# Fused q/k handling in the first stage: projection scale folded into the weights, both projections evacuated, split and squared by one instruction each, semaphores counted per chunk

A Trainium2 kernel in raw Bass, reviewed for correctness before it was run.

## The reference

~~~python
import numpy as np
import jax
import jax.numpy as jnp
def _softmax(x, axis=-1):
    return jax.nn.softmax(x, axis=axis)
def _gelu(x):
    return jax.nn.gelu(x, approximate=True)
def _silu(x):
    return jax.nn.silu(x)
def _sigmoid(x):
    return jax.nn.sigmoid(x)
def _layernorm(x, axis=-1, eps=1e-05):
    m = jnp.mean(x, axis=axis, keepdims=True)
    v = jnp.var(x, axis=axis, keepdims=True)
    return (x - m) / jnp.sqrt(v + eps)
def _scatter_add(tgt, idx, src, axis=0):
    return tgt.at[idx].add(src)
def _segment_sum(src, seg, n):
    return jax.ops.segment_sum(src, seg, n)
kernel_name = 'mk_vit_tower_d1_tok_img512_r4_cf2d34'
def setup_inputs(seed: int=0):
    np.random.seed(seed)
    _w = jnp.asarray
    def _rec_inputs():
        import jax
        import jax.numpy as jnp
        _rk = jax.random.key(seed)
        x = -0.00040386 + 0.999972 * jax.random.normal(jax.random.fold_in(_rk, 1), (4, 3, 224, 224), jnp.float32)
        return x
    x = _rec_inputs()
    def _L0_tok_setup():
        import jax, jax.numpy as jnp
        import numpy as np
        PATCH = 4
        EMBED = 128
        def _extract_patches(x):
            B, C, H, Wd = x.shape
            p = PATCH
            x = x.reshape(B, C, H // p, p, Wd // p, p)
            x = x.transpose(0, 2, 4, 1, 3, 5)
            return x.reshape(B, H // p * (Wd // p), C * p * p)
        key = jax.random.key(seed)
        k1, k2, k3, k4 = jax.random.split(key, 4)
        x = jax.random.normal(k1, (64, 3, 64, 64), dtype=jnp.float32)
        W = jax.random.normal(k2, (EMBED, PATCH * PATCH * 3), dtype=jnp.float32) * 0.1
        b = jax.random.normal(k3, (EMBED,), dtype=jnp.float32) * 0.1
        cls = jax.random.normal(k4, (1, 1, EMBED), dtype=jnp.float32)
        return {'x': x, 'W': W, 'b': b, 'cls': cls}
    _L0_tok_all = _L0_tok_setup()
    _L0_tok_in = {k: v for k, v in _L0_tok_all.items() if k in ('W', 'b', 'cls')}
    del _L0_tok_all
    def _L0_attn_setup():
        import jax, jax.numpy as jnp
        import numpy as np
        import math
        HIDDEN = 128
        NUM_HEADS = 8
        HEAD_DIM = HIDDEN // NUM_HEADS
        NUM_BUCKETS = 32
        MAX_DISTANCE = 128
        def _relative_position_bucket(rel_pos, bidirectional=True):
            num_buckets = NUM_BUCKETS
            ret = 0
            if bidirectional:
                num_buckets //= 2
                ret = (rel_pos > 0).astype(jnp.int32) * num_buckets
                rel_pos = jnp.abs(rel_pos)
            else:
                rel_pos = -jnp.minimum(rel_pos, 0)
            max_exact = num_buckets // 2
            is_small = rel_pos < max_exact
            safe = jnp.maximum(rel_pos, 1).astype(jnp.float32)
            val_if_large = max_exact + (jnp.log(safe / max_exact) / math.log(MAX_DISTANCE / max_exact) * (num_buckets - max_exact)).astype(jnp.int32)
            val_if_large = jnp.minimum(val_if_large, num_buckets - 1)
            return ret + jnp.where(is_small, rel_pos, val_if_large)
        key = jax.random.key(seed)
        ks = jax.random.split(key, 6)
        B, S = (4, 512)
        std = 1.0 / math.sqrt(HIDDEN)
        inp = {'x': jax.random.normal(ks[0], (B, S, HIDDEN), dtype=jnp.float32), 'Wq': jax.random.normal(ks[1], (HIDDEN, HIDDEN), dtype=jnp.float32) * std, 'Wk': jax.random.normal(ks[2], (HIDDEN, HIDDEN), dtype=jnp.float32) * std, 'Wv': jax.random.normal(ks[3], (HIDDEN, HIDDEN), dtype=jnp.float32) * std, 'Wo': jax.random.normal(ks[4], (HIDDEN, HIDDEN), dtype=jnp.float32) * std, 'bias_table': jax.random.normal(ks[5], (NUM_BUCKETS, NUM_HEADS), dtype=jnp.float32) * 0.02}
        return inp
    _L0_attn_all = _L0_attn_setup()
    _L0_attn_in = {k: v for k, v in _L0_attn_all.items() if k in ('Wq', 'Wk', 'Wv', 'Wo', 'bias_table')}
    del _L0_attn_all
    def _L0_ffn_setup():
        import jax, jax.numpy as jnp
        import numpy as np
        B, S, D = (32, 128, 128)
        E, H, O, K = (8, 512, 128, 2)
        key = jax.random.key(seed)
        ks = jax.random.split(key, 5)
        sc = lambda k, shape, scale: jax.random.normal(k, shape, jnp.float32) * scale
        return {'x': sc(ks[0], (B, S, D), 1.0), 'attn_w': sc(ks[1], (D, 1), 0.05), 'attn_b': jnp.zeros((1,), jnp.float32), 'gate_w': sc(ks[2], (D, E), 0.05), 'gate_b': jnp.zeros((E,), jnp.float32), 'w1': sc(ks[3], (E, D, H), 0.02), 'b1': jnp.zeros((E, H), jnp.float32), 'w2': sc(ks[4], (E, H, O), 0.02), 'b2': jnp.zeros((E, O), jnp.float32)}
    _L0_ffn_all = _L0_ffn_setup()
    _L0_ffn_in = {k: v for k, v in _L0_ffn_all.items() if k in ('attn_w', 'attn_b', 'gate_w', 'gate_b', 'w1', 'b1', 'w2', 'b2')}
    del _L0_ffn_all
    return {'x': x, 'L0_tok_W': _L0_tok_in['W'], 'L0_tok_b': _L0_tok_in['b'], 'L0_tok_cls': _L0_tok_in['cls'], 'L0_attn_Wq': _L0_attn_in['Wq'], 'L0_attn_Wk': _L0_attn_in['Wk'], 'L0_attn_Wv': _L0_attn_in['Wv'], 'L0_attn_Wo': _L0_attn_in['Wo'], 'L0_attn_bias_table': _L0_attn_in['bias_table'], 'L0_ffn_attn_w': _L0_ffn_in['attn_w'], 'L0_ffn_attn_b': _L0_ffn_in['attn_b'], 'L0_ffn_gate_w': _L0_ffn_in['gate_w'], 'L0_ffn_gate_b': _L0_ffn_in['gate_b'], 'L0_ffn_w1': _L0_ffn_in['w1'], 'L0_ffn_b1': _L0_ffn_in['b1'], 'L0_ffn_w2': _L0_ffn_in['w2'], 'L0_ffn_b2': _L0_ffn_in['b2']}
def reference(x, L0_tok_W, L0_tok_b, L0_tok_cls, L0_attn_Wq, L0_attn_Wk, L0_attn_Wv, L0_attn_Wo, L0_attn_bias_table, L0_ffn_attn_w, L0_ffn_attn_b, L0_ffn_gate_w, L0_ffn_gate_b, L0_ffn_w1, L0_ffn_b1, L0_ffn_w2, L0_ffn_b2):
    import jax
    import jax.numpy as jnp
    def _L0_tok_ref(x, W, b, cls):
        import jax, jax.numpy as jnp
        import numpy as np
        PATCH = 4
        EMBED = 128
        def _extract_patches(x):
            B, C, H, Wd = x.shape
            p = PATCH
            x = x.reshape(B, C, H // p, p, Wd // p, p)
            x = x.transpose(0, 2, 4, 1, 3, 5)
            return x.reshape(B, H // p * (Wd // p), C * p * p)
        patches = _extract_patches(x)
        emb = jnp.einsum('blk,ek->ble', patches, W) + b
        B = x.shape[0]
        cls_tok = jnp.broadcast_to(cls, (B, 1, EMBED))
        return jnp.concatenate([cls_tok, emb], axis=1)
    def _L0_attn_ref(x, Wq, Wk, Wv, Wo, bias_table):
        import jax, jax.numpy as jnp
        import numpy as np
        import math
        HIDDEN = 128
        NUM_HEADS = 8
        HEAD_DIM = HIDDEN // NUM_HEADS
        NUM_BUCKETS = 32
        MAX_DISTANCE = 128
        def _relative_position_bucket(rel_pos, bidirectional=True):
            num_buckets = NUM_BUCKETS
            ret = 0
            if bidirectional:
                num_buckets //= 2
                ret = (rel_pos > 0).astype(jnp.int32) * num_buckets
                rel_pos = jnp.abs(rel_pos)
            else:
                rel_pos = -jnp.minimum(rel_pos, 0)
            max_exact = num_buckets // 2
            is_small = rel_pos < max_exact
            safe = jnp.maximum(rel_pos, 1).astype(jnp.float32)
            val_if_large = max_exact + (jnp.log(safe / max_exact) / math.log(MAX_DISTANCE / max_exact) * (num_buckets - max_exact)).astype(jnp.int32)
            val_if_large = jnp.minimum(val_if_large, num_buckets - 1)
            return ret + jnp.where(is_small, rel_pos, val_if_large)
        B, S, _ = x.shape
        T = S
        scale = HEAD_DIM ** (-0.5)
        def split_heads(t, L):
            return t.reshape(B, L, NUM_HEADS, HEAD_DIM).transpose(0, 2, 1, 3)
        q = split_heads(x @ Wq, S)
        k = split_heads(x @ Wk, T)
        v = split_heads(x @ Wv, T)
        rel = jnp.arange(T, dtype=jnp.int32)[None, :] - jnp.arange(S, dtype=jnp.int32)[:, None]
        buckets = _relative_position_bucket(rel, bidirectional=True)
        pos_bias = bias_table[buckets]
        pos_bias = pos_bias.transpose(2, 0, 1)[None]
        attn = jnp.einsum('bhsd,bhtd->bhst', q, k) * scale + pos_bias
        attn = jax.nn.softmax(attn, axis=-1)
        out = jnp.einsum('bhst,bhtd->bhsd', attn, v)
        out = out.transpose(0, 2, 1, 3).reshape(B, S, HIDDEN)
        return out @ Wo
    def _L0_ffn_ref(x, attn_w, attn_b, gate_w, gate_b, w1, b1, w2, b2):
        import jax, jax.numpy as jnp
        import numpy as np
        B, S, D = (32, 128, 128)
        E, H, O, K = (8, 512, 128, 2)
        scores = x @ attn_w + attn_b
        aw = jax.nn.softmax(scores, axis=1)
        pooled = jnp.sum(x * aw, axis=1)
        gates = jax.nn.softmax(pooled @ gate_w + gate_b, axis=-1)
        _, idx = jax.lax.top_k(gates, K)
        mask = jnp.sum(jax.nn.one_hot(idx, E, dtype=gates.dtype), axis=-2)
        g = gates * mask
        g = g / (jnp.sum(g, axis=-1, keepdims=True) + 1e-09)
        h = jax.nn.gelu(jnp.einsum('bsd,edh->ebsh', x, w1) + b1[:, None, None, :], approximate=False)
        eo = jax.nn.gelu(jnp.einsum('ebsh,eho->ebso', h, w2) + b2[:, None, None, :], approximate=False)
        return jnp.einsum('ebso,be->bso', eo, g)
    h = _L0_tok_ref(x, L0_tok_W, L0_tok_b, L0_tok_cls)
    h = h + _L0_attn_ref(_layernorm(h, axis=-1), L0_attn_Wq, L0_attn_Wk, L0_attn_Wv, L0_attn_Wo, L0_attn_bias_table)
    h = h + _L0_ffn_ref(_layernorm(h, axis=-1), L0_ffn_attn_w, L0_ffn_attn_b, L0_ffn_gate_w, L0_ffn_gate_b, L0_ffn_w1, L0_ffn_b1, L0_ffn_w2, L0_ffn_b2)
    return h
_drawn_inputs = setup_inputs
def setup_inputs(seed=0):
    import zlib
    import numpy as np
    out = dict(_drawn_inputs(seed))
    spreads = {'L0_ffn_gate_b': (0.0, 0.8), 'L0_ffn_b1': (0.0, 0.694), 'L0_ffn_b2': (0.0, 0.1)}
    factors = {'L0_attn_bias_table': 64.0, 'L0_ffn_attn_w': 8.0}
    for name, (base, spread) in spreads.items():
        noise = np.random.default_rng([zlib.crc32(name.encode()), seed]).standard_normal(out[name].shape)
        drawn = base * np.exp(spread * noise) if base else spread * noise
        out[name] = jnp.asarray(drawn.astype(out[name].dtype))
    for name, factor in factors.items():
        out[name] = (out[name] * factor).astype(out[name].dtype)
    return out
~~~

## The kernel before

This version passed the check below.

Parts that the change does not touch are left out, as marked.

~~~python
from contextlib import ExitStack
import numpy as np
import concourse.bass as bass
from concourse import mybir
F32 = mybir.dt.float32
BF16 = mybir.dt.bfloat16
I32 = mybir.dt.int32
ALU = mybir.AluOpType
ACT = mybir.ActivationFunctionType
AX_X = mybir.AxisListType.X
P = 128
HEADS = 8
HD = P // HEADS
PATCH = 4
CH = 8
GROUP = 2
SBUFS = 3
PBUF = 6
LAG = SBUFS
BUCKETS = 32
REACH = 91
BAND = P + 2 * REACH
PAIRS = 96
ROWS = PAIRS + 6
EPS = 1e-5
SAFE = 24.0
# ... lines 27 to 40 left out
def sizes(B, S):
    T = S * S + 1
    W = -(-T // CH)
# ... lines 44 to 51 left out
    return groups + tail
def build(nc, B, S, d):
    T, W, TP, KT = sizes(B, S)
    LAST = T - (KT - 1) * P
    NBH = B * HEADS
    CHUNKS = B * CH
    NR = BAND + P - 1
    WIDE = KT * P + T
    E, H = 8, 512
    assert B % 2 == 0
    HS = H // P
    q_parts = nc.dram_tensor("q_parts", (3, B, P, TP), BF16, kind="Internal")
    k_parts = nc.dram_tensor("k_parts", (3, B, P, TP), BF16, kind="Internal")
    v_rows = nc.dram_tensor("v_rows", (B, P, KT, P), F32, kind="Internal")
    shift_rows = nc.dram_tensor("shift_rows", (NBH, 6, TP), BF16, kind="Internal")
    band_rows = nc.dram_tensor("band_rows", (HEADS, NR), F32, kind="Internal")
    band_tiles = nc.dram_tensor("band_tiles", (HEADS, P, BAND), F32, kind="Internal")
    wide_rows = nc.dram_tensor("wide_rows", (HEADS, WIDE), F32, kind="Internal")
    o_parts = nc.dram_tensor("o_parts", (NBH, CH, 32, W), F32, kind="Internal")
    top = ExitStack()
    with top:
        def sbuf(ctx, name, shape, dt=F32):
            return ctx.enter_context(nc.sbuf_tensor(name, shape, dt))
        def semaphore(ctx, name):
            return ctx.enter_context(nc.semaphore(name))
        to_prime = []
        def primed(ctx, name, start=1):
            s = semaphore(ctx, name)
            to_prime.append((s, start))
            return s
        def prime(pool):
            for s, start in to_prime:
                pool.sem_inc(s, start)
            to_prime.clear()
        ps = top.enter_context(nc.psum_tensor("ps", [P, 8, 512], F32))
# ... lines 87 to 91 left out
        with ctx:
# ... lines 93 to 119 left out
            s_load = semaphore(ctx, "s_load")
            s_x = semaphore(ctx, "s_x")
            s_set = semaphore(ctx, "s_set")
            s_h_mm = semaphore(ctx, "s_h_mm")
            s_h = primed(ctx, "s_h")
            s_xc_mm = semaphore(ctx, "s_xc_mm")
            s_wc = semaphore(ctx, "s_wc")
            s_hsel = semaphore(ctx, "s_hsel")
            s_n2 = semaphore(ctx, "s_n2")
            s_n2k = semaphore(ctx, "s_n2k")
            s_xc = primed(ctx, "s_xc")
            s_sq = semaphore(ctx, "s_sq")
            s_var = semaphore(ctx, "s_var")
            s_std = primed(ctx, "s_std")
            s_rstd = semaphore(ctx, "s_rstd")
            s_ln = primed(ctx, "s_ln")
            s_qk_mm = semaphore(ctx, "s_qk_mm")
            s_qk_sq = semaphore(ctx, "s_qk_sq")
            s_p0 = semaphore(ctx, "s_p0")
            s_rest = primed(ctx, "s_rest")
            s_p1 = semaphore(ctx, "s_p1")
# ... lines 141 to 147 left out
            s_band_mm = semaphore(ctx, "s_band_mm")
            s_band = semaphore(ctx, "s_band")
            s_right = semaphore(ctx, "s_right")
            s_shift = semaphore(ctx, "s_shift")
            s_zero = semaphore(ctx, "s_zero")
            s_init_out = semaphore(ctx, "s_init_out")
            s_chain = semaphore(ctx, "s_chain")
            s_fl = semaphore(ctx, "s_fl")
            s_fl_mm = semaphore(ctx, "s_fl_mm")
            H_PS, XC_PS, VAR_PS, Q_PS, NORM_PS, V_PS = 0, 1, 2, 3, 5, 6
            VG = -(-KT // 4)
# ... lines 159 to 161 left out
            STEPS = CH + 3
            blk = ctx.enter_context(nc.Block())
            @blk.sync
            def _(sp):
# ... lines 166 to 175 left out
                sp.wait_ge(s_init_out, 16)
                sp.dma_start(band_tiles.ap(), bass.AP(band_rows, P - 1, [[NR, HEADS], [-1, P], [1, BAND]])).then_inc(s_init_out, 16)
                sp.wait_ge(s_shift, 3)
                sp.wait_ge(s_zero, 1)
                for b in range(B):
                    sp.dma_start(shift_rows.ap()[b * HEADS:(b + 1) * HEADS], shift_sb[:]).then_inc(s_init_out, 16)
                with sp.Fori(0, B) as b:
                    for c in range(CH):
                        sp.wait_ge(s_zero, 1)
                        sp.wait_ge(s_p2, at(b * 2 * CH + 2 * c + 2))
                        for j, dst in ((0, q_parts), (1, k_parts)):
                            sp.dma_start(dst.ap()[:, bass.ds(b, 1), :, c * W:(c + 1) * W].rearrange("r b p w -> p (b r) w"),
                                         parts[:, c % 2, j]).then_inc(s_parts_out[c % 2], 16)
                    sp.wait_ge(s_zero, 1)
                    sp.wait_ge(s_v, at(b * VG + VG))
                    sp.dma_start(v_rows.ap()[bass.ds(b, 1), :, 0:KT - 1].rearrange("b p k f -> p (b k) f"),
                                 v_sb[:, 0:KT - 1]).then_inc(s_v_out, 16)
                    sp.dma_start(v_rows.ap()[bass.ds(b, 1), 0:LAST, KT - 1].rearrange("b p f -> p (b f)"),
                                 v_sb[0:LAST, KT - 1]).then_inc(s_v_out, 16)
# ... lines 195 to 197 left out
                sp.wait_ge(s_v_out, at(32 * B))
                for i in range(2):
                    sp.wait_ge(s_parts_out[i], at(CHUNKS * 16))
            @blk.tensor
            def _(pe):
                pe.wait_ge(s_load, 16 * 9)
                nc.tensor.matmul(ps[0:HEADS, V_PS, 0:NR], table[:], pick[:], start=True, stop=True).then_inc(s_band_mm, 1)
                pe.wait_ge(s_set, 4)
                pe.wait_ge(s_wc, 3)
                pe.wait_ge(s_hsel, 1)
                pe.wait_ge(s_x, 32 * B)
                pe.wait_ge(s_band, 1)
                with pe.Fori(0, B) as b:
                    n0 = b * CH
                    for s in range(STEPS):
                        c = s - 1
                        if 0 <= c < CH:
                            pe.wait_ge(s_sq, n0 + c + 1)
                            pe.wait_ge(s_std, at(n0 + c))
                            nc.tensor.matmul(ps[:, VAR_PS, 0:W], mean_w[:], sq[:, c % 2], start=True, stop=True).then_inc(s_var, 1)
                        c = s - 2
                        if 0 <= c < CH:
                            pe.wait_ge(s_ln, at(n0 + c + 1))
                            pe.wait_ge(s_rest, at((n0 + c) * 2))
                            for j, w in ((0, wq), (1, wk)):
                                nc.tensor.matmul(ps[:, Q_PS + j, 0:W], w[:], ln[:, c * W:(c + 1) * W],
                                                 start=True, stop=True).then_inc(s_qk_mm, 1)
                        if s < CH:
                            x = xt[:, bass.ds(b, 1), s * W:(s + 1) * W]
                            pe.wait_ge(s_xc, at(n0 + s))
                            pe.wait_ge(s_h, at(n0 + s))
                            nc.tensor.matmul(ps[:, XC_PS, 0:W], w_cen[:], x, start=True, stop=True).then_inc(s_xc_mm, 1)
                            nc.tensor.matmul(ps[:, H_PS, 0:W], w_emb[:], x, start=True, stop=True).then_inc(s_h_mm, 1)
                        for g, grp in enumerate(v_groups):
                            if v_step[g] != s:
                                continue
                            pe.wait_ge(s_v, at(b * VG + max(g - 1, 0)))
                            for i, t in enumerate(grp):
                                n = min(P, T - t * P)
                                last = nc.tensor.matmul(ps[0:n, V_PS + g % 2, i * P:(i + 1) * P], ln[:, t * P:t * P + n], wv[:],
                                                        start=True, stop=True)
                            last.then_inc(s_v_mm, 1)
                        c = s - 3
                        if 0 <= c < CH:
                            pe.wait_ge(s_qk_sq, (n0 + c + 1) * 2)
                            pe.wait_ge(s_norm, at(n0 + c))
                            for j in range(2):
                                last = nc.tensor.matmul(ps[32 * j:32 * j + 32, NORM_PS, 0:W], hsel_b[:], qk_sq[:, c % 2, j],
                                                        start=True, stop=True, tile_position=(0, 32 * j))
                            last.then_inc(s_norm_mm, 1)
                pe.wait_ge(s_fl, 1)
                nc.tensor.matmul(ps[0:1, NORM_PS, 0:1], fl[:, 3:4], mean_w[0:HEADS, 0:1], start=True, stop=True).then_inc(s_fl_mm, 1)
            @blk.scalar
            def _(act):
                act.wait_ge(s_set, 4)
                with act.Fori(0, B) as b:
                    n0 = b * CH
                    for s in range(STEPS):
                        c = s - 1
                        if 0 <= c < CH:
                            act.wait_ge(s_var, n0 + c + 1)
                            act.wait_ge(s_ln, at(n0 + max(c - 1, 0)))
                            nc.scalar.activation(std[:, c % 2], ps[:, VAR_PS, 0:W], ACT.Sqrt, bias=eps_t[:, 0:1]).then_inc(s_std, 1)
                        c = s - 2
                        if 0 <= c < CH:
                            act.wait_ge(s_parts_out[c % 2], at(b * (CH * 16) + (c // 2) * 32))
                            act.wait_ge(s_norm_mm, at(n0 + max(c - 1, 0)))
                            for j, scale in ((0, HD ** -0.5), (1, 1.0)):
                                act.wait_ge(s_qk_mm, (n0 + c) * 2 + j + 1)
                                nc.scalar.activation(qk_sq[:, c % 2, j], ps[:, Q_PS + j, 0:W], ACT.Square, scale=scale).then_inc(s_qk_sq, 1)
                                nc.scalar.mul(parts[:, c % 2, j, 0], ps[:, Q_PS + j, 0:W], scale).then_inc(s_p0, 1)
                        if s < CH:
                            act.wait_ge(s_xc_mm, n0 + s + 1)
                            if s >= 2:
                                act.wait_ge(s_var, n0 + s - 1)
                            nc.scalar.activation(sq[:, s % 2], ps[:, XC_PS, 0:W], ACT.Square).then_inc(s_sq, 1)
                            act.wait_ge(s_ln, at(n0 + max(s - 1, 0)))
                            nc.scalar.copy(xc[:, s % 2], ps[:, XC_PS, 0:W]).then_inc(s_xc, 1)
                            act.wait_ge(s_h_mm, n0 + s + 1)
                            nc.scalar.copy(h_all[:, bass.ds(b, 1), s * W:(s + 1) * W], ps[:, H_PS:H_PS + 1, 0:W]).then_inc(s_h, 1)
                        for g, grp in enumerate(v_groups):
                            if v_step[g] != s:
# ... lines 280 to 286 left out
                            if full:
                                last = nc.scalar.copy(v_sb[:, full[0]:full[-1] + 1],
                                                      ps[:, V_PS + g % 2, 0:len(full) * P].rearrange("p (t f) -> p t f", f=P))
                            last.then_inc(s_v, 1)
            @blk.gpsimd
            def _(pool):
                prime(pool)
                nc.gpsimd.memset(xt[0:48, :, T:TP], 0.0).then_inc(s_set, 1)
                nc.gpsimd.memset(xt[0:48, :, 0:1], 0.0).then_inc(s_set, 1)
                nc.gpsimd.memset(mean_w[:], 1.0 / P).then_inc(s_set, 1)
                nc.gpsimd.memset(eps_t[:], EPS).then_inc(s_set, 1)
                nc.gpsimd.memset(shift_sb[:, 0:3], 0.0).then_inc(s_zero, 1)
                with pool.Fori(0, B) as b:
                    n0 = b * CH
                    for s in range(STEPS):
                        c = s - 1
                        if 0 <= c < CH:
                            pool.wait_ge(s_rstd, n0 + c + 1)
                            if c == 0:
                                pool.wait_ge(s_v_mm, at(b * VG))
                            nc.gpsimd.tensor_tensor(ln[:, c * W:(c + 1) * W], xc[:, c % 2], std[:, c % 2], ALU.mult).then_inc(s_ln, 1)
                        c = s - 2
                        if 0 <= c < CH:
                            for j in range(2):
                                pool.wait_ge(s_p1, (n0 + c) * 2 + j + 1)
                                nc.gpsimd.tensor_tensor(parts[:, c % 2, j, 2], rest[:, c % 2, j], parts[:, c % 2, j, 1],
                                                        ALU.subtract).then_inc(s_p2, 1)
            @blk.vector
            def _(dve):
                dve.wait_ge(s_load, 16 * 9)
                nc.vector.reduce_sum(w_mean[:, 0:1], w_emb[:], AX_X).then_inc(s_wc, 1)
                nc.vector.tensor_copy(hsel_b[:], hsel[:]).then_inc(s_hsel, 1)
                dve.wait_ge(s_wc, 1)
                nc.vector.tensor_scalar(w_mean[:, 1:2], w_mean[:, 0:1], 1.0 / P, None, ALU.mult).then_inc(s_wc, 1)
                dve.wait_ge(s_wc, 2)
                nc.vector.tensor_scalar(w_cen[:], w_emb[:], w_mean[:, 1:2], None, ALU.subtract).then_inc(s_wc, 1)
                dve.wait_ge(s_band_mm, 1)
                nc.vector.tensor_copy(band_sb[:], ps[0:HEADS, V_PS, 0:NR]).then_inc(s_band, 1)
                dve.wait_ge(s_band, 1)
                src = band_sb[:, 0:1]
                for i in range(3):
                    nc.vector.tensor_copy(shift_sb[:, 3 + i], src.to_broadcast([HEADS, TP])).then_inc(s_shift, 1)
                    dve.wait_ge(s_shift, i + 1)
                    nc.vector.tensor_tensor(right_sb[:, i:i + 1], src, shift_sb[:, 3 + i, 0:1], ALU.subtract).then_inc(s_right, 1)
                    dve.wait_ge(s_right, i + 1)
                    src = right_sb[:, i:i + 1]
                with dve.Fori(0, B) as b:
                    n0 = b * CH
                    for s in range(STEPS):
                        c = s - 1
                        if 0 <= c < CH:
                            dve.wait_ge(s_std, at(n0 + c + 1))
                            nc.vector.reciprocal(std[:, c % 2], std[:, c % 2]).then_inc(s_rstd, 1)
                        c = s - 2
                        if 0 <= c < CH:
                            for j, scale in ((0, HD ** -0.5), (1, 1.0)):
                                dve.wait_ge(s_p0, (n0 + c) * 2 + j + 1)
                                dve.wait_ge(s_p2, at((n0 + max(c - 2, 0)) * 2 + (j + 1) * (c >= 2)))
                                nc.vector.scalar_tensor_tensor(rest[:, c % 2, j], ps[:, Q_PS + j, 0:W], scale, parts[:, c % 2, j, 0],
                                                               ALU.mult, ALU.subtract).then_inc(s_rest, 1)
                                dve.wait_ge(s_rest, at((n0 + c) * 2 + j + 1))
                                nc.vector.tensor_copy(parts[:, c % 2, j, 1], rest[:, c % 2, j]).then_inc(s_p1, 1)
                        c = s - 3
                        if 0 <= c < CH:
                            dve.wait_ge(s_norm_mm, at(n0 + c + 1))
                            nc.vector.reduce_max(norms[:, bass.ds(b * CH + c, 1)], ps[0:64, NORM_PS, 0:W], AX_X).then_inc(s_norm, 1)
                dve.wait_ge(s_norm, at(CHUNKS))
                nc.vector.tensor_reduce(n2[:], norms[:].rearrange("h (b c) -> h b c", b=B), AX_X, ALU.max).then_inc(s_n2, 1)
                dve.wait_ge(s_n2k, 16)
                nc.vector.tensor_tensor(n2p[:], n2[0:HEADS], n2k[:], ALU.mult).then_inc(s_chain, 1)
                dve.wait_ge(s_chain, 1)
                nc.vector.reduce_max(fl[:, 0:1], n2p[:], AX_X).then_inc(s_chain, 1)
                nc.vector.tensor_reduce(fl[:, 1:2], band_sb[:], AX_X, ALU.max, apply_absolute_value=True).then_inc(s_chain, 1)
                dve.wait_ge(s_chain, 3)
                nc.vector.tensor_scalar(fl[:, 2:3], fl[:, 0:1], SAFE * SAFE, None, ALU.is_gt).then_inc(s_chain, 1)
                dve.wait_ge(s_chain, 4)
                nc.vector.scalar_tensor_tensor(fl[:, 3:4], fl[:, 1:2], SAFE, fl[:, 2:3], ALU.is_gt, ALU.add).then_inc(s_fl, 1)
                dve.wait_ge(s_fl_mm, 1)
                nc.vector.tensor_scalar(flag_i[:], ps[0:1, NORM_PS, 0:1], float(P), None, ALU.mult).then_inc(s_chain, 1)
                dve.wait_ge(s_chain, 5)
        ctx = ExitStack()
        with ctx:
# ... lines 369 to 379 left out
            s_const = semaphore(ctx, "g_const")
            s_pad = semaphore(ctx, "g_pad")
            s_wide_mm = semaphore(ctx, "g_wide_mm")
            s_wide = semaphore(ctx, "g_wide")
            s_wide_out = semaphore(ctx, "g_wide_out")
            s_in = semaphore(ctx, "g_in")
            s_bias = semaphore(ctx, "g_bias")
            s_mm = semaphore(ctx, "g_mm")
            s_add = semaphore(ctx, "g_add")
            s_max = primed(ctx, "g_max")
            s_row = semaphore(ctx, "g_row")
            s_left = semaphore(ctx, "g_left")
            s_neg = semaphore(ctx, "g_neg")
# ... lines 393 to 396 left out
            def _(sp):
                flag = sp.value_load(flag_i[0:1, 0:1], min_val=0, max_val=2 * HEADS)
                with sp.If(flag > 0):
# ... lines 400 to 405 left out
                    with sp.Fori(0, NBH) as n:
# ... lines 407 to 409 left out
                        for m in (3, 2, 1):
                            q_src = bass.AP(q_parts, n * (HD * TP), [[plane, m], [TP, HD], [1, TP]])
                            k_src = bass.AP(k_parts, n * (HD * TP) + (3 - m) * plane, [[0, m], [TP, HD], [1, TP]])
                            sp.dma_start(qg[row:row + m * HD, 0:TP], q_src).then_inc(s_in, 16)
                            sp.dma_start(kg[row:row + m * HD], k_src).then_inc(s_in, 16)
                            row += m * HD
                        with sp.Fori(0, KT) as qt:
# ... lines 417 to 421 left out
                        for part in range(3):
                            off = n * (6 * TP) + part * TP
                            sp.dma_start(bass.AP(shift_rows, off, [[1, P], [P, KT - 1], [1, 1]]), neg_parts[:, part, 0:KT - 1].unsqueeze(2),
                                         allow_slow_non_contiguous=True).then_inc(s_neg_out, 16)
                            sp.dma_start(bass.AP(shift_rows, off + (KT - 1) * P, [[1, LAST], [1, 1]]), neg_parts[0:LAST, part, KT - 1:KT],
                                         allow_slow_non_contiguous=True).then_inc(s_neg_out, 16)
                    sp.wait_ge(s_neg_out, at(96 * NBH))
            @blk.gpsimd
            def _(pool):
                prime(pool)
                flag = pool.value_load(flag_i[0:1, 0:1], min_val=0, max_val=2 * HEADS)
                with pool.If(flag > 0):
                    nc.gpsimd.memset(qg[:, TP:KT * P], 0.0).then_inc(s_pad, 1)
            @blk.tensor
            def _(pe):
                flag = pe.value_load(flag_i[0:1, 0:1], min_val=0, max_val=2 * HEADS)
                with pe.If(flag > 0):
                    pe.wait_ge(s_const, 32)
                    for j, (a, z) in enumerate(wide_cuts):
                        if j >= 8:
                            pe.wait_ge(s_wide, j - 7)
                        nc.tensor.matmul(ps[0:HEADS, j % 8, 0:z - a], table_g[:], pick_w[:, a:z], start=True, stop=True).then_inc(s_wide_mm, 1)
                    pe.wait_ge(s_wide, len(wide_cuts))
                    pe.wait_ge(s_pad, 1)
                    with pe.Fori(0, NBH) as n:
                        with pe.Fori(0, KT) as qt:
                            pe.wait_ge(s_in, (n + 1) * 96)
                            pe.wait_ge(s_max, at((n * KT + qt) * CH))
                            for c in range(CH):
                                nc.tensor.matmul(ps[:, c, 0:W], qg[:, bass.ds(qt * P, P)], kg[:, c * W:(c + 1) * W],
                                                 start=True, stop=True).then_inc(s_mm, 1)
            @blk.scalar
            def _(act):
                pass
            @blk.vector
            def _(dve):
                flag = dve.value_load(flag_i[0:1, 0:1], min_val=0, max_val=2 * HEADS)
                with dve.If(flag > 0):
# ... lines 460 to 462 left out
                    with dve.Fori(0, NBH) as n:
                        with dve.Fori(0, KT) as qt:
                            u0 = (n * KT + qt) * CH
                            dve.wait_ge(s_bias, (n * KT + qt + 1) * 16)
                            for c in range(CH):
                                keys = min(W, T - c * W)
                                last_key = T - 1 - c * W
                                dve.wait_ge(s_mm, u0 + c + 1)
                                dve.wait_ge(s_max, at(u0 + max(c - 1, 0)))
                                backwards = bass.AP(bias_q, last_key, [[T, P], [-1, keys]])
                                nc.vector.tensor_tensor(biased[:, c % 2, 0:keys], ps[:, c, 0:keys], backwards, ALU.add).then_inc(s_add, 1)
# ... lines 474 to 478 left out
                        dve.wait_ge(s_neg_out, at(n * 96))
                        nc.vector.tensor_scalar(left[:, 0], row_max[:], -1.0, None, ALU.mult).then_inc(s_left, 1)
                        for part in range(3):
                            dve.wait_ge(s_left, n * 3 + part + 1)
                            nc.vector.tensor_copy(neg_parts[:, part], left[:, part % 2]).then_inc(s_neg, 1)
                            dve.wait_ge(s_neg, n * 3 + part + 1)
                            if part < 2:
                                nc.vector.tensor_tensor(left[:, (part + 1) % 2], left[:, part % 2], neg_parts[:, part], ALU.subtract).then_inc(s_left, 1)
        ctx = ExitStack()
        with ctx:
# ... lines 489 to 496 left out
            s_init = semaphore(ctx, "s_init")
            s_ld = [semaphore(ctx, f"s_ld{i}") for i in range(2)]
            s_score = semaphore(ctx, "s_score")
            s_first = semaphore(ctx, "s_first")
            s_band2 = semaphore(ctx, "s_band2")
# ... lines 502 to 504 left out
            s_vld = [semaphore(ctx, f"s_vld{i}") for i in range(2)]
            s_shuf = semaphore(ctx, "s_shuf")
            s_inv = semaphore(ctx, "s_inv")
# ... lines 508 to 510 left out
            NG = len(groups)
            assert NG % PBUF == 0 and NG % SBUFS == 0
            O_PS = 6
            NLD = 8
            PIECES = 8
# ... lines 516 to 526 left out
            NBG = len(banded)
# ... lines 528 to 535 left out
            def _(sp):
                plane = B * P * TP
                def load_head(n, par):
                    row = 0
                    for m in (3, 2, 1):
                        q_src = bass.AP(q_parts, n * (HD * TP), [[plane, m], [TP, HD], [1, TP]])
                        k_src = bass.AP(k_parts, n * (HD * TP) + (3 - m) * plane, [[0, m], [TP, HD], [1, TP]])
                        sp.dma_start(qa[row:row + m * HD, par], q_src).then_inc(s_ld[par], 16)
                        sp.dma_start(ka[row:row + m * HD, par], k_src).then_inc(s_ld[par], 16)
                        row += m * HD
                    sp.dma_start(qa[PAIRS:ROWS, par], shift_rows.ap()[bass.ds(n, 1)].rearrange("n r t -> (n r) t")).then_inc(s_ld[par], 16)
                    sp.dma_start(toep[:, par], band_tiles.ap()[bass.ds(n % HEADS, 1)].rearrange("h p n -> p (h n)")).then_inc(s_ld[par], 16)
                    v_src = v_rows.ap()[bass.ds(n // HEADS, 1), :, :, bass.ds((n % HEADS) * HD, HD)].rearrange("b p k f -> p (b k) f")
                    sp.dma_start(va[:, par, 0:KT - 1, 0:HD], v_src[:, 0:KT - 1]).then_inc(s_vld[par], 16)
                    sp.dma_start(va[0:LAST, par, KT - 1, 0:HD], v_src[0:LAST, KT - 1]).then_inc(s_vld[par], 16)
                def store_head(n):
                    sp.wait_ge(s_init, 2)
# ... lines 553 to 567 left out
            @blk.gpsimd
            def _(pool):
                prime(pool)
                nc.gpsimd.memset(ka[PAIRS:P], 1.0).then_inc(s_init, 1)
                pool.wait_ge(s_init, 1)
                nc.gpsimd.memset(va[:, :, :, HD:32], 1.0).then_inc(s_init, 1)
                with pool.Fori(0, NBH) as n:
                    pool.wait_ge(s_init, 2)
                    pool.wait_ge(s_inv, (n + 1) * PIECES)
                    pool.wait_ge(s_o_out, at(32 * n))
                    nc.gpsimd.tensor_tensor(o_norm[:].rearrange("p b w -> p (b w)"), o_sb[:], inv[:], ALU.mult).then_inc(s_norm_o, 1)
            @blk.tensor
            def _(pe):
                pe.wait_ge(s_init, 2)
                def scores(k, par, g):
# ... lines 583 to 586 left out
                    for i in order(g):
# ... lines 588 to 598 left out
                        if g in banded and len(groups[g]) > 1 and i == order(g)[0]:
                            last.then_inc(s_first, 1)
                    last.then_inc(s_score, 1)
                def values(k, par, g):
                    n0 = (2 * k + par) * NG
# ... lines 604 to 609 left out
                    for i, (kt, c) in enumerate(groups[g]):
                        keys = min(P, T - kt * P)
                        quad = 32 * (c % 4)
                        last = nc.tensor.matmul(ps[quad:quad + 32, O_PS + c // 4, 0:W], va[0:keys, par, kt], pr[0:keys, g % PBUF, i],
                                                start=(kt == 0), stop=(kt == KT - 1), tile_position=(0, quad))
                    last.then_inc(s_pv, 1)
                    return last
                def pair(k, last):
                    steps = [(k, par, g) for par in range(2) for g in range(NG)]
                    ahead = steps[LAG:] + ([] if last else [(k + 1, 0, g) for g in range(LAG)])
# ... lines 620 to 646 left out
            def _(dve):
                def bias(k, par, some):
                    for g in some:
# ... lines 650 to 652 left out
                        for i, a, z, t in band_parts(g):
# ... lines 654 to 658 left out
                            last = nc.vector.tensor_tensor(out, out, toep[0:keys, par, t:t + z - a], ALU.add)
                        last.then_inc(s_band2, 1)
                early = [g for g in banded if g < LAG]
                late = banded[len(early):]
                pauses = [i for i, g in enumerate(late) if g + 1 not in late][:PIECES + 1]
                def finish(k, par, following):
# ... lines 665 to 672 left out
                    def piece(j):
                        if j == 0:
                            nc.vector.stream_shuffle(inv[:], o_sb[:], [HD + i % HD for i in range(32)]).then_inc(s_shuf, 1)
                            dve.wait_ge(s_shuf, n + 1)
                        else:
# ... lines 678 to 698 left out
        ABUFS = 4
        ctx = ExitStack()
        with ctx:
# ... lines 702 to 725 left out
            s_w = semaphore(ctx, "s3_w")
            s_set = semaphore(ctx, "s3_set")
            s_in = [semaphore(ctx, f"s3_in{i}") for i in range(ABUFS)]
            s_y = primed(ctx, "s3_y")
            s_h2 = primed(ctx, "s3_h2")
            s_mean = semaphore(ctx, "s3_mean")
            s_xc = primed(ctx, "s3_xc")
            s_sq = semaphore(ctx, "s3_sq")
            s_var_mm = semaphore(ctx, "s3_var_mm")
            s_var = primed(ctx, "s3_var")
            s_sc_mm = semaphore(ctx, "s3_sc_mm")
            s_sc = primed(ctx, "s3_sc")
            s_std = semaphore(ctx, "s3_std")
            s_rstd = semaphore(ctx, "s3_rstd")
            s_ln = primed(ctx, "s3_ln")
            s_nmx = semaphore(ctx, "s3_nmx")
            s_e = semaphore(ctx, "s3_e")
            s_pooled = primed(ctx, "s3_pooled")
            s_lg_mm = semaphore(ctx, "s3_lg_mm")
            s_lg = semaphore(ctx, "s3_lg")
            s_ge = semaphore(ctx, "s3_ge")
            s_idx = semaphore(ctx, "s3_idx")
            s_ew = semaphore(ctx, "s3_ew")
            s_chain = semaphore(ctx, "s3_chain")
            s_rank = semaphore(ctx, "s3_rank")
            s_gsc = semaphore(ctx, "s3_gsc")
            s_hid_mm = semaphore(ctx, "s3_hid_mm")
            s_hid = primed(ctx, "s3_hid")
            s_eo_mm = semaphore(ctx, "s3_eo_mm")
            s_eo = primed(ctx, "s3_eo")
            s_acc = primed(ctx, "s3_acc")
            s_out = semaphore(ctx, "s3_out")
            Y_PS, MEAN_PS, VAR_PS, EO_PS, HID_PS = 0, 1, 2, 3, 4
            UNITS = [(c, e) for c in range(CH) for e in range(2)]
            NU = len(UNITS)
            CHAIN, RANK = 13, 6
            SLOTS = NU
            EARLY = 5
            HALF = CH // 2
            SQRT = {HALF + 3: 0, CH + 3: 1}
            LN = {HALF + 4 + i: [i] for i in range(HALF)}
            LN.update({CH + 4: [HALF, HALF + 1], CH + 5: [HALF + 2, HALF + 3]})
            SC = {s + 1: cs for s, cs in LN.items()}
            MAX_SLOT, POOL_SLOT, GATE_SLOT = CH + 6, CH + 7, CH + 9
            GATING = GATE_SLOT + 1
# ... lines 771 to 798 left out
            def _(sp):
# ... lines 800 to 803 left out
                def load_attention(b, c):
                    sp.wait_ge(s_set, 2)
                    sp.wait_ge(s_y, at(b * CH + max(c - ABUFS + 1, 0)))
                    head = CH * 32 * W
                    src = bass.AP(o_parts, b * (HEADS * head) + c * 32 * W, [[head, HEADS], [W, HD], [1, W]])
# ... lines 809 to 834 left out
            @blk.gpsimd
            def _(pool):
                prime(pool)
                nc.gpsimd.iota(iota8[:], [[E, 2], [1, E]], base=0, channel_multiplier=0,
                               allow_small_or_imprecise_dtypes=True).then_inc(s_set, 1)
                with pool.Fori(0, B) as b:
                    for c in range(CH):
                        pool.wait_ge(s_set, 2)
                        pool.wait_ge(s_acc, at(b * NU + 2 * c + 2))
                        n = min(W, T - c * W)
                        pool.dma_start(d["out"][bass.ds(b, 1), :, c * W:c * W + n].rearrange("b p w -> p (b w)"),
                                       h_all[:, bass.ds(b, 1), c * W:c * W + n].rearrange("p b w -> p (b w)")).then_inc(s_out, 16)
                pool.wait_ge(s_out, 16 * CHUNKS)
            @blk.tensor
            def _(pe):
                pe.wait_ge(s_w, 16 * 5)
                pe.wait_ge(s_set, 2)
                def gating(b, s):
                    n0 = b * CH
                    c = s - 3
                    if 0 <= c < CH:
                        pe.wait_ge(s_sq, n0 + c + 1)
                        pe.wait_ge(s_var, at(n0 + c))
                        if c == 0 and not (isinstance(b, int) and b == 0):
                            pe.wait_ge(s_lg, b)
                        nc.tensor.matmul(ps[:, VAR_PS, 0:W], mean_w[:], sq[:, c % 2], start=True, stop=True).then_inc(s_var_mm, 1)
                    c = s - 1
                    if 0 <= c < CH:
# ... lines 863 to 866 left out
                        nc.tensor.matmul(ps[:, MEAN_PS, 0:W], mean_w[:], h_all[:, bass.ds(b, 1), c * W:(c + 1) * W],
                                         start=True, stop=True).then_inc(s_mean, 1)
                    for c in SC.get(s, []):
                        pe.wait_ge(s_ln, at(n0 + c + 1))
# ... lines 871 to 877 left out
                        nc.tensor.matmul(ps[:, bank:bank + 1, 0:W], pool_wr[:], ln_all[:, bass.ds(b, 1), c * W:(c + 1) * W],
                                         start=True, stop=True).then_inc(s_sc_mm, 1)
                    if s < CH:
                        pe.wait_ge(s_in[s % ABUFS], b * (CH // ABUFS * 16) + (s // ABUFS + 1) * 16)
                        pe.wait_ge(s_h2, at(n0 + s))
                        if s == 0:
                            pe.wait_ge(s_sc, at(n0))
                        nc.tensor.matmul(ps[:, Y_PS, 0:W], wo[:], att[:, s % ABUFS], start=True, stop=True).then_inc(s_y, 1)
                    if s == GATE_SLOT:
                        pe.wait_ge(s_pooled, at(b + 1))
                        nc.tensor.matmul(ps[:, VAR_PS, 0:E], pooled[:], gate_w[:], start=True, stop=True).then_inc(s_lg_mm, 1)
                def experts(b, par, s):
                    if s == 0:
                        pe.wait_ge(s_ew, (b + 1) * 128)
                    if s < NU:
                        c, e = UNITS[s]
                        for half in range(2):
                            pe.wait_ge(s_hid, at(b * 2 * NU + max(2 * s + half - 1, 0)))
                            for i in range(2):
                                sl = 2 * half + i
                                last = nc.tensor.matmul(ps[:, HID_PS + sl:HID_PS + sl + 1, 0:W], w1[:, 2 * par + e, sl * P:(sl + 1) * P],
                                                        ln_all[:, bass.ds(b, 1), c * W:(c + 1) * W], start=True, stop=True)
                            last.then_inc(s_hid_mm, 1)
                    if s >= 1:
                        c, e = UNITS[s - 1]
                        pe.wait_ge(s_hid, at(b * 2 * NU + 2 * s))
                        pe.wait_ge(s_eo, at(b * NU + s - 1))
                        for sl in range(HS):
                            last = nc.tensor.matmul(ps[:, EO_PS, 0:W], w2[:, 2 * par + e, sl], hid[:, (s - 1) % 2, sl],
                                                    start=(sl == 0), stop=(sl == HS - 1))
                        last.then_inc(s_eo_mm, 1)
                run(pe, experts, gating)
            @blk.scalar
            def _(act):
                act.wait_ge(s_w, 16 * 5)
                def gating(b, s):
                    n0 = b * CH
                    c = s - 3
                    if 0 <= c < CH:
                        act.wait_ge(s_var_mm, n0 + c + 1)
                        act.wait_ge(s_ln, at(n0))
                        nc.scalar.copy(dev[:, c * W:(c + 1) * W], ps[:, VAR_PS, 0:W]).then_inc(s_var, 1)
                    c = s - 2
                    if 0 <= c < CH:
                        act.wait_ge(s_xc, at(n0 + c + 1))
                        if c >= 2:
                            act.wait_ge(s_var_mm, n0 + c - 1)
                        nc.scalar.activation(sq[:, c % 2], xc[:, c * W:(c + 1) * W], ACT.Square).then_inc(s_sq, 1)
                    if s in SQRT:
                        half = SQRT[s]
# ... lines 928 to 1048 left out
def kernel(**inputs):
# ... lines 1050 to 1052 left out
    B, C, S = x.shape[0], x.shape[1], x.shape[2] // PATCH
    T, W, TP, KT = sizes(B, S)
# ... lines 1055 to 1073 left out
    for name, a in arrays.items():
        a = np.ascontiguousarray(a)
        feed[f"in_{name}"] = a
        d[name] = nc.dram_tensor(f"in_{name}", a.shape, mybir.dt.from_np(a.dtype), kind="ExternalInput").ap()
    d["out"] = nc.dram_tensor("out_0", (B, P, T), F32, kind="ExternalOutput").ap()
# ... lines 1079 to 1082 left out
~~~

## The change

The first stage splits each projected q and k chunk into three bf16 parts and squares it for the norm bound. This version scales `wq` once by `HD ** -0.5`, which is exactly 0.25, so that q and k need the same treatment. On ScalarE, VectorE and GpSimd each per-projection pair of instructions then becomes one instruction; those that read PSUM run over banks `Q_PS:Q_PS + 2`. Semaphores advance once per chunk, and ScalarE writes the leading bf16 part before the square so that VectorE can start on the remainder sooner.

~~~diff
--- before.py
+++ after.py
@@ -57,8 +57,9 @@
     CHUNKS = B * CH
     NR = BAND + P - 1
     WIDE = KT * P + T
     E, H = 8, 512
+    assert HD == 16
     assert B % 2 == 0
     HS = H // P
     q_parts = nc.dram_tensor("q_parts", (3, B, P, TP), BF16, kind="Internal")
     k_parts = nc.dram_tensor("k_parts", (3, B, P, TP), BF16, kind="Internal")
@@ -181,9 +182,9 @@
                     sp.dma_start(shift_rows.ap()[b * HEADS:(b + 1) * HEADS], shift_sb[:]).then_inc(s_init_out, 16)
                 with sp.Fori(0, B) as b:
                     for c in range(CH):
                         sp.wait_ge(s_zero, 1)
-                        sp.wait_ge(s_p2, at(b * 2 * CH + 2 * c + 2))
+                        sp.wait_ge(s_p2, at(b * CH + c + 1))
                         for j, dst in ((0, q_parts), (1, k_parts)):
                             sp.dma_start(dst.ap()[:, bass.ds(b, 1), :, c * W:(c + 1) * W].rearrange("r b p w -> p (b r) w"),
                                          parts[:, c % 2, j]).then_inc(s_parts_out[c % 2], 16)
                     sp.wait_ge(s_zero, 1)
@@ -203,9 +204,9 @@
                 pe.wait_ge(s_load, 16 * 9)
                 nc.tensor.matmul(ps[0:HEADS, V_PS, 0:NR], table[:], pick[:], start=True, stop=True).then_inc(s_band_mm, 1)
                 pe.wait_ge(s_set, 4)
                 pe.wait_ge(s_wc, 3)
-                pe.wait_ge(s_hsel, 1)
+                pe.wait_ge(s_hsel, 2)
                 pe.wait_ge(s_x, 32 * B)
                 pe.wait_ge(s_band, 1)
                 with pe.Fori(0, B) as b:
                     n0 = b * CH
@@ -217,12 +218,12 @@
                             nc.tensor.matmul(ps[:, VAR_PS, 0:W], mean_w[:], sq[:, c % 2], start=True, stop=True).then_inc(s_var, 1)
                         c = s - 2
                         if 0 <= c < CH:
                             pe.wait_ge(s_ln, at(n0 + c + 1))
-                            pe.wait_ge(s_rest, at((n0 + c) * 2))
+                            pe.wait_ge(s_rest, at(n0 + c))
                             for j, w in ((0, wq), (1, wk)):
-                                nc.tensor.matmul(ps[:, Q_PS + j, 0:W], w[:], ln[:, c * W:(c + 1) * W],
-                                                 start=True, stop=True).then_inc(s_qk_mm, 1)
+                                last = nc.tensor.matmul(ps[:, Q_PS + j, 0:W], w[:], ln[:, c * W:(c + 1) * W], start=True, stop=True)
+                            last.then_inc(s_qk_mm, 1)
                         if s < CH:
                             x = xt[:, bass.ds(b, 1), s * W:(s + 1) * W]
                             pe.wait_ge(s_xc, at(n0 + s))
                             pe.wait_ge(s_h, at(n0 + s))
@@ -238,9 +239,9 @@
                                                         start=True, stop=True)
                             last.then_inc(s_v_mm, 1)
                         c = s - 3
                         if 0 <= c < CH:
-                            pe.wait_ge(s_qk_sq, (n0 + c + 1) * 2)
+                            pe.wait_ge(s_qk_sq, n0 + c + 1)
                             pe.wait_ge(s_norm, at(n0 + c))
                             for j in range(2):
                                 last = nc.tensor.matmul(ps[32 * j:32 * j + 32, NORM_PS, 0:W], hsel_b[:], qk_sq[:, c % 2, j],
                                                         start=True, stop=True, tile_position=(0, 32 * j))
@@ -261,12 +262,11 @@
                         c = s - 2
                         if 0 <= c < CH:
                             act.wait_ge(s_parts_out[c % 2], at(b * (CH * 16) + (c // 2) * 32))
                             act.wait_ge(s_norm_mm, at(n0 + max(c - 1, 0)))
-                            for j, scale in ((0, HD ** -0.5), (1, 1.0)):
-                                act.wait_ge(s_qk_mm, (n0 + c) * 2 + j + 1)
-                                nc.scalar.activation(qk_sq[:, c % 2, j], ps[:, Q_PS + j, 0:W], ACT.Square, scale=scale).then_inc(s_qk_sq, 1)
-                                nc.scalar.mul(parts[:, c % 2, j, 0], ps[:, Q_PS + j, 0:W], scale).then_inc(s_p0, 1)
+                            act.wait_ge(s_qk_mm, n0 + c + 1)
+                            nc.scalar.copy(parts[:, c % 2, :, 0], ps[:, Q_PS:Q_PS + 2, 0:W]).then_inc(s_p0, 1)
+                            nc.scalar.activation(qk_sq[:, c % 2], ps[:, Q_PS:Q_PS + 2, 0:W], ACT.Square).then_inc(s_qk_sq, 1)
                         if s < CH:
                             act.wait_ge(s_xc_mm, n0 + s + 1)
                             if s >= 2:
                                 act.wait_ge(s_var, n0 + s - 1)
@@ -306,17 +306,17 @@
                                 pool.wait_ge(s_v_mm, at(b * VG))
                             nc.gpsimd.tensor_tensor(ln[:, c * W:(c + 1) * W], xc[:, c % 2], std[:, c % 2], ALU.mult).then_inc(s_ln, 1)
                         c = s - 2
                         if 0 <= c < CH:
-                            for j in range(2):
-                                pool.wait_ge(s_p1, (n0 + c) * 2 + j + 1)
-                                nc.gpsimd.tensor_tensor(parts[:, c % 2, j, 2], rest[:, c % 2, j], parts[:, c % 2, j, 1],
-                                                        ALU.subtract).then_inc(s_p2, 1)
+                            pool.wait_ge(s_p1, n0 + c + 1)
+                            nc.gpsimd.tensor_tensor(parts[:, c % 2, :, 2], rest[:, c % 2], parts[:, c % 2, :, 1],
+                                                    ALU.subtract).then_inc(s_p2, 1)
             @blk.vector
             def _(dve):
                 dve.wait_ge(s_load, 16 * 9)
                 nc.vector.reduce_sum(w_mean[:, 0:1], w_emb[:], AX_X).then_inc(s_wc, 1)
                 nc.vector.tensor_copy(hsel_b[:], hsel[:]).then_inc(s_hsel, 1)
+                nc.vector.tensor_scalar(wq[:], wq[:], HD ** -0.5, None, ALU.mult).then_inc(s_hsel, 1)
                 dve.wait_ge(s_wc, 1)
                 nc.vector.tensor_scalar(w_mean[:, 1:2], w_mean[:, 0:1], 1.0 / P, None, ALU.mult).then_inc(s_wc, 1)
                 dve.wait_ge(s_wc, 2)
                 nc.vector.tensor_scalar(w_cen[:], w_emb[:], w_mean[:, 1:2], None, ALU.subtract).then_inc(s_wc, 1)
@@ -338,15 +338,14 @@
                             dve.wait_ge(s_std, at(n0 + c + 1))
                             nc.vector.reciprocal(std[:, c % 2], std[:, c % 2]).then_inc(s_rstd, 1)
                         c = s - 2
                         if 0 <= c < CH:
-                            for j, scale in ((0, HD ** -0.5), (1, 1.0)):
-                                dve.wait_ge(s_p0, (n0 + c) * 2 + j + 1)
-                                dve.wait_ge(s_p2, at((n0 + max(c - 2, 0)) * 2 + (j + 1) * (c >= 2)))
-                                nc.vector.scalar_tensor_tensor(rest[:, c % 2, j], ps[:, Q_PS + j, 0:W], scale, parts[:, c % 2, j, 0],
-                                                               ALU.mult, ALU.subtract).then_inc(s_rest, 1)
-                                dve.wait_ge(s_rest, at((n0 + c) * 2 + j + 1))
-                                nc.vector.tensor_copy(parts[:, c % 2, j, 1], rest[:, c % 2, j]).then_inc(s_p1, 1)
+                            dve.wait_ge(s_p0, n0 + c + 1)
+                            dve.wait_ge(s_p2, at(n0 + max(c - 1, 0)))
+                            nc.vector.tensor_tensor(rest[:, c % 2], ps[:, Q_PS:Q_PS + 2, 0:W], parts[:, c % 2, :, 0],
+                                                    ALU.subtract).then_inc(s_rest, 1)
+                            dve.wait_ge(s_rest, at(n0 + c + 1))
+                            nc.vector.tensor_copy(parts[:, c % 2, :, 1], rest[:, c % 2]).then_inc(s_p1, 1)
                         c = s - 3
                         if 0 <= c < CH:
                             dve.wait_ge(s_norm_mm, at(n0 + c + 1))
                             nc.vector.reduce_max(norms[:, bass.ds(b * CH + c, 1)], ps[0:64, NORM_PS, 0:W], AX_X).then_inc(s_norm, 1)
~~~

## The check

The check is the build for the chip, then a run in the instruction-level simulator with its race detector on. The run must end, and the outputs must be finite and agree with the reference within bounds. The ways it can end:

A. it passes
B. a data race: two accesses to the same memory (SBUF, PSUM or DRAM) that nothing orders, a PSUM bank conflict among them
C. a semaphore race: a wait that different increments can meet, or an increment or clear that is not ordered with a wait and can change what the wait sees
D. deadlock or hang: instructions wait on each other for ever, whether the build finds the cycle, the simulator stops, or the run times out
E. NaN or inf turns up in an output or on the way
F. wrong values: finite, but they differ from the reference by more than the check allows
G. a read of memory that was never written or still holds another tile's data, or an access out of bounds
H. the build refuses the kernel: no space, an operand or instruction that the hardware rules do not allow, or a check of the builder such as low-precision accumulation
I. the chip stops the program with an error

## The review, before the run

**Counts.** `s_qk_mm`, `s_p0`, `s_qk_sq`, `s_rest`, `s_p1` and `s_p2` now rise once per chunk, 8 per image. Every visible wait was halved to match.
- SP waits for `at(b * CH + c + 1)` on `s_p2` before storing chunk c, which is right.
- VectorE waits for `at(n0 + max(c - 1, 0))`, so chunk c-2 has left `rest` before its slot is rewritten.
- No wait exceeds its supply, and no cycle appears.

**Weight scale.** `wq` is rewritten after `s_load >= 16 * 9`. PE now waits for `s_hsel >= 2`; both increments come from VectorE in order. 0.25 is a power of two, so the values do not change.

**Shapes.** `parts[:, c % 2, :, 0]`, `rest[:, c % 2]` and the two-bank PSUM slice are all [128, 2, W]. The subtraction is PSUM minus part 0, as before, with only one PSUM input.

**SBUF reuse.**
- `parts` is protected by `s_parts_out`, and transitively by `s_p0` for VectorE and GpSimd.
- `qk_sq` is protected by `s_norm_mm`.
- `rest` is protected by `s_p2`.

**PSUM banks 3 and 4.** This place deserves the least trust, because the order on ScalarE was reversed. Before, `Square` on a bank came first and `mul` signalled `s_p0`, so `s_p0` meant that ScalarE had finished with that bank. VectorE read bank 3 while ScalarE worked on bank 4. Now `copy` signals `s_p0`, and `Square` over both banks follows it with no wait between.

First consequence: VectorE waits for `s_p0 >= n0 + c + 1` and an earlier `s_p2`, then runs `tensor_tensor(rest..., ps[:, Q_PS:Q_PS + 2, 0:W], ...)`. At that moment ScalarE runs `activation(qk_sq..., ps[:, Q_PS:Q_PS + 2, 0:W], ACT.Square)`. Both read the same banks on all four quadrants, and nothing orders them. The Trainium skill's PSUM page says that a ScalarE read against a VectorE read of one bank and quadrant is a collision, with an error and mostly wrong data. This occurs on every chunk.

Second consequence: PE may overwrite the banks under `Square`. Before chunk c it waits for `s_ln` and for `s_rest` at `at(n0 + c)`. `s_rest` now proves only that the previous `copy` and the subtraction are done. The wait on `s_qk_sq` for chunk c-1 stands later in the same step.
- For s = 3 to 8, PE has already waited for `s_sq >= n0 + s`. That square of chunk s-1 follows `Square` of chunk s-3 on ScalarE, so the order holds by accident.
- At s = 9, c = s-1 = 8 is out of range and that wait is gone. PE writes q/k chunk 7 after `s_ln >= at(n0 + 8)` and `s_rest >= at(n0 + 7)`.
- The `s_ln` chain goes back to the `Sqrt` of chunk 7 in ScalarE step 8, which precedes `Square` of chunk 6 in that step. The `s_rest` chain goes back to the `copy` of chunk 6.
- The last `s_qk_sq` wait, in step 8, was for `n0 + 6`, which covers chunks 0 to 5.
- The `s_v` waits trail two groups behind and do not reach ScalarE step 8.

So the chunk 7 matmuls write banks 3 and 4 with no order against `Square` of chunk 6 reading them, once per image. The next image is safe, because step 10 waits for `s_qk_sq >= n0 + 8`.

In time, `Square` should end slightly before the VectorE subtraction, so values may come out right. A detector that follows ordering still sees an unordered read and write. A repair is to put `Square` before `copy` again, or to make VectorE wait for `s_qk_sq`, which also covers PE through `s_rest`.

Chances: A 7%, B 86%, C 2%, D 1%, E 0.5%, F 1%, G 0.5%, H 1.5%, I 0.5%.

Forecast: B

## The result

The version failed with a data race.

~~~text
PsumBankConflict: PSUM bank conflict (core 0): DVE READ(ps) and the earlier Activation READ(ps) both use PSUM bank 3, partitions 0-31, and nothing orders them: the earlier instruction is Activation instruction #10 and engine DVE is only synchronized with Activation instructions through #9. Two engines may not access one 2048-byte PSUM bank within the same 32-partition quadrant at the same time, reads included and whether or not their bytes overlap (here partitions 0-127 on Activation and 0-127 on DVE): the bank is one single-ported RAM per partition and the hardware does not arbitrate. On trn2 the NEFF runs to completion and NRT reports TRAINIUM_NC_ERROR_TYPE_PSUM_COLLISION (NRT_EXEC_COMPLETED_WITH_ERR, code 1004), a colliding read can return corrupted data and a colliding Activation or DVE write is mostly dropped; measured for every pairing of a PE write, an Activation read or write and a DVE read or write in one block, clean across quadrants and across banks. Order the two with a semaphore wait, or put them on different banks. (neuron-cc's scheduler fences such pairs, in a pass concourse does not run; Tile serializes the accesses to each PSUM bank.)
Prior Instruction I-494 : ACT Activation out=[dt.bfloat16@qk_sq_set:[[1572, 128], [1, 786]]] in=[dt.float32@ps_set+1536:[[4096, 128], [512, 2], [1, 393]], 0, 1, 0] func=ActivationFunctionType.Square  update:S[s_qk_sq]++1
Current Instruction I-807 : DVE TensorTensor wait:S[s_p2]>=R[DVE_tmp_803] out=[dt.float32@rest_set:[[1572, 128], [1, 786]]] in=[dt.float32@ps_set+1536:[[4096, 128], [512, 2], [1, 393]], dt.bfloat16@parts_set:[[4716, 128], [1179, 2], [1, 393]]] op=AluOpType.subtract  update:S[s_rest]++1
~~~

## The repair

A later version passed the same check. Against the failing version:

~~~diff
--- before.py
+++ after.py
@@ -258,20 +258,20 @@
                         if 0 <= c < CH:
                             act.wait_ge(s_var, n0 + c + 1)
                             act.wait_ge(s_ln, at(n0 + max(c - 1, 0)))
                             nc.scalar.activation(std[:, c % 2], ps[:, VAR_PS, 0:W], ACT.Sqrt, bias=eps_t[:, 0:1]).then_inc(s_std, 1)
                         c = s - 2
                         if 0 <= c < CH:
                             act.wait_ge(s_parts_out[c % 2], at(b * (CH * 16) + (c // 2) * 32))
                             act.wait_ge(s_norm_mm, at(n0 + max(c - 1, 0)))
                             act.wait_ge(s_qk_mm, n0 + c + 1)
+                            nc.scalar.activation(qk_sq[:, c % 2], ps[:, Q_PS:Q_PS + 2, 0:W], ACT.Square).then_inc(s_qk_sq, 1)
                             nc.scalar.copy(parts[:, c % 2, :, 0], ps[:, Q_PS:Q_PS + 2, 0:W]).then_inc(s_p0, 1)
-                            nc.scalar.activation(qk_sq[:, c % 2], ps[:, Q_PS:Q_PS + 2, 0:W], ACT.Square).then_inc(s_qk_sq, 1)
                         if s < CH:
                             act.wait_ge(s_xc_mm, n0 + s + 1)
                             if s >= 2:
                                 act.wait_ge(s_var, n0 + s - 1)
                             nc.scalar.activation(sq[:, s % 2], ps[:, XC_PS, 0:W], ACT.Square).then_inc(s_sq, 1)
                             act.wait_ge(s_ln, at(n0 + max(s - 1, 0)))
                             nc.scalar.copy(xc[:, s % 2], ps[:, XC_PS, 0:W]).then_inc(s_xc, 1)
                             act.wait_ge(s_h_mm, n0 + s + 1)
                             nc.scalar.copy(h_all[:, bass.ds(b, 1), s * W:(s + 1) * W], ps[:, H_PS:H_PS + 1, 0:W]).then_inc(s_h, 1)
~~~

## Why

**The fault.** The change reversed two ScalarE reads of the q and k banks without moving the signal that lets VectorE in. The failing lines are:

`nc.scalar.copy(parts[:, c % 2, :, 0], ps[:, Q_PS:Q_PS + 2, 0:W]).then_inc(s_p0, 1)`

`nc.scalar.activation(qk_sq[:, c % 2], ps[:, Q_PS:Q_PS + 2, 0:W], ACT.Square).then_inc(s_qk_sq, 1)`

VectorE's subtraction reads the same two banks after `dve.wait_ge(s_p0, n0 + c + 1)` and a wait on `s_p2`. Neither wait says anything about `Square` of the same chunk, whose only signal is `s_qk_sq`. VectorE never waits on that semaphore.

**How the message comes about.** The named pair is `qk_sq`'s `Square` on Activation and the DVE `TensorTensor` into `rest`. Both read `ps_set+1536`. That offset is 3 times 512 fp32 words, so it is the start of bank 3, and the pattern goes on into bank 4.

The instruction numbers fit chunk 0 of the first image. Step 0 issues three Activation instructions (`sq`, `xc`, `h_all`) and step 1 issues four (a `Sqrt` and the same three). Step 2 issues a `Sqrt`, then `copy`, then `Square`. Counted from one, `copy` is #9 and `Square` is #10, provided that the left-out lines issue no v evacuation in steps 0 and 1. The message says that DVE is synchronized through #9, which is exactly what a wait on `s_p0` gives.

**Why the earlier version passed.** There, `Square` on bank `Q_PS + j` came before the `mul` that raised `s_p0`. VectorE's read of that bank therefore followed both ScalarE reads of it.

**The repair.** It moves the `Square` line above the `copy` line and changes nothing else. `s_p0` is now raised by the later of the two reads, so VectorE's existing wait covers both. This is a cure: the missing order now exists, and the check passed. The price is that VectorE starts only after `Square`.

**A second gap closed by the same move.** In the failing version, the q/k matmuls of chunk 7 in step 9 wait for `s_rest` at `at(n0 + c)` and for `s_ln`. By the visible lines, neither reaches `Square` of chunk 6. After the repair, `s_rest` for chunk 6 implies its `s_p0`, and so its `Square`. No run shows this gap, because the tool's report is of the read pair. It also rests on `v_step`, which is set in lines left out.

**Lines with no part in it.** The assertion on `HD`, the scaling of `wq` with `s_hsel` at 2, the single `s_qk_mm` increment, the halved counts and the GpSimd subtraction all stand unchanged in the passing version. Merging two banks into one instruction is not the fault in itself either, since the merged forms remain.

**Not settled.** No run shows the values that the failing version would have produced, or the other repair of making VectorE wait for `s_qk_sq` (not run).

## On a chip

It would probably do harm on a chip too: the Trainium skill's PSUM page says that a ScalarE read and a VectorE read overlapping on one bank and quadrant raise `PSUM_COLLISION` (status 1004), and that the readers mostly get wrong data. Here `Square` follows `copy` with no wait, and the subtraction waits for `copy` and an earlier `s_p2`, so overlap is likely, but no chip run of this kernel is shown.

## The review in hindsight

The review named the failing pair and the right letter. The deciding step was to ask what `s_p0` proves under the new order: "Now `copy` signals `s_p0`, and `Square` over both banks follows it with no wait between." From there it found no wait that orders VectorE's subtraction after `Square`, and applied the rule that two reads of one bank and quadrant by different engines also conflict.

One sentence to read with care is "In time, `Square` should end slightly before the VectorE subtraction, so values may come out right." The sentence after it speaks of an unordered read and write, so it concerns the chunk 7 matmuls, which wait for that subtraction through `s_rest`. It is no comfort for the read pair, where the harm comes from two engines using a bank at the same moment and, by the review's own statement, the data read is mostly wrong.

The finding on PE and `Square` of chunk 6 agrees with the visible lines, but it is confirmed by no run. Its remark about the `s_v` waits depends on `v_step`, whose lines are left out.

## What to carry to other kernels

When two instructions on one engine are swapped, check every semaphore that the first of them now raises: it can cover what came before it in the queue, not what follows. In PSUM, treat a second reader on another engine like a writer, because two reads of one bank and quadrant need an order too. If one signal is to release a bank, attach it to the last access that the engine makes to that bank, and then follow the chain to the matmul that overwrites it.
